# A change to a kernel

A Trainium2 kernel in Tile for eight cores. Each change is traced through the code before it is run; then its result is given, and at the end why.

## The inputs

From the reference program:

~~~python
kernel_name = 'mk_seq_preln_d1_jaxref_r4_29c9e0'
_drawn_inputs = setup_float32
def setup_float32(seed: int=0):
    np.random.seed(seed)
    _w = jnp.asarray
    def _L0_attn_setup():
        import jax, jax.numpy as jnp
        import numpy as np
        NUM_HEADS = 16
        def _l2_normalize_complex(z):
            n = jnp.sqrt(jnp.sum(jnp.abs(z) ** 2, axis=-1, keepdims=True))
            return z / n
        key = jax.random.key(0)
        k1, k2, k3, k4 = jax.random.split(key, 4)
        B, S, D = (4, 1024, 512)
        scale = 1.0 / np.sqrt(D)
        return {'x': jax.random.normal(k1, (B, S, D), dtype=jnp.float32), 'W_q': jax.random.normal(k2, (D, D), dtype=jnp.float32) * scale, 'W_kv': jax.random.normal(k3, (D, D), dtype=jnp.float32) * scale, 'W_o': jax.random.normal(k4, (D, D), dtype=jnp.float32) * scale}
    _L0_attn_in = _L0_attn_setup()
    def _L0_ffn_setup():
        import jax, jax.numpy as jnp
        import numpy as np
        B, S, H, I = (1, 64, 512, 1536)
        def _quantized_matmul(x, w, scale):
            wq = w.astype(jnp.float8_e4m3fn).astype(x.dtype)
            y = jnp.einsum('bsi,io->bso', x, wq)
            return y * scale
        key = jax.random.key(0)
        ks = jax.random.split(key, 7)
        return {'x': jax.random.normal(ks[0], (B, S, H), dtype=jnp.float32), 'gate_w': jax.random.normal(ks[1], (H, I), dtype=jnp.float32) * 0.02, 'up_w': jax.random.normal(ks[2], (H, I), dtype=jnp.float32) * 0.02, 'down_w': jax.random.normal(ks[3], (I, H), dtype=jnp.float32) * 0.02, 'gate_scale': jax.random.uniform(ks[4], (I,), dtype=jnp.float32, minval=0.5, maxval=1.5), 'up_scale': jax.random.uniform(ks[5], (I,), dtype=jnp.float32, minval=0.5, maxval=1.5), 'down_scale': jax.random.uniform(ks[6], (H,), dtype=jnp.float32, minval=0.5, maxval=1.5)}
    _L0_ffn_in = _L0_ffn_setup()
    _d = {'L0_attn_x': _L0_attn_in['x'], 'L0_attn_W_q': _L0_attn_in['W_q'], 'L0_attn_W_kv': _L0_attn_in['W_kv'], 'L0_attn_W_o': _L0_attn_in['W_o'], 'L0_ffn_gate_w': _L0_ffn_in['gate_w'], 'L0_ffn_up_w': _L0_ffn_in['up_w'], 'L0_ffn_down_w': _L0_ffn_in['down_w'], 'L0_ffn_gate_scale': _L0_ffn_in['gate_scale'], 'L0_ffn_up_scale': _L0_ffn_in['up_scale'], 'L0_ffn_down_scale': _L0_ffn_in['down_scale']}
    _x0 = _d['L0_attn_x']
    _d['L0_attn_x'] = jax.random.normal(jax.random.fold_in(jax.random.key(0), 1), (4, 512, 512), dtype=_x0.dtype)
    del _x0
    return _d
def setup_float32(seed=0):
    import zlib
    import numpy as np
    out = dict(_drawn_inputs(seed))
    spreads = {}
    factors = {}
    for name, (base, spread) in spreads.items():
        noise = np.random.default_rng([zlib.crc32(name.encode()), seed]).standard_normal(out[name].shape)
        drawn = base * np.exp(spread * noise) if base else spread * noise
        out[name] = jnp.asarray(drawn.astype(out[name].dtype))
    for name, factor in factors.items():
        out[name] = (out[name] * factor).astype(out[name].dtype)
    return out
def setup_inputs():
    return {k: jnp.asarray(v).astype(jnp.bfloat16) for k, v in setup_float32(0).items()}
~~~

## The kernel

This version passes the check below. Lines that stand in the diff are not repeated here, as marked.

~~~python
import numpy as np
from concourse import mybir
from concourse.libnrt import (
    PhysicalAddress,
    get_dma_mask_from_physical,
    logical_to_physical_core_id,
)
BF = mybir.dt.bfloat16
F32 = mybir.dt.float32
U16 = mybir.dt.uint16
I32 = mybir.dt.int32
# ... lines 12 to 20 stand in the diff
        "L0_ffn_down_scale": ("hbm",),
    }
def _bf16(a):
    import ml_dtypes
    return np.ascontiguousarray(a.astype(ml_dtypes.bfloat16))
def _constants():
    n = np.arange(32)
    re = np.zeros((32, 16))
    im = np.zeros((32, 16))
    g_rr = np.zeros((16, 32))
    g_ii = np.zeros((16, 32))
    g_x = np.zeros((16, 32))
    alt = (-1.0) ** n
    re[:, 0] = 1 / np.sqrt(32)
    im[:, 0] = alt / np.sqrt(32)
    g_rr[0] = 1 / 32
    g_ii[0] = alt / 32
    for j in range(1, 16):
        c = np.cos(2 * np.pi * j * n / 32)
        s = np.sin(2 * np.pi * j * n / 32)
        re[:, j] = np.sqrt(2 / 32) * c
        im[:, j] = -np.sqrt(2 / 32) * s
# ... lines 43 to 60 stand in the diff
def _mask(arm, src, dst):
    return get_dma_mask_from_physical(_phys(arm, src), _phys(arm, dst))
def _send(cc, arm, dst, out_ap, in_ap, sem):
    pa = PhysicalAddress.from_phys(_phys(arm, dst), node_id=arm.node_id_4)
    cc.remote_dma(
        out_ap,
        in_ap,
        remote_sem=sem,
        pid=pa.pnc,
        routing_id=pa.rid,
        dma_engine_mask=_mask(arm, arm.logical % 8, dst),
    )
def kernel(tc, ins, outs):
    nc = tc.nc
    x_d, wq_d, wkv_d, wo_d = (ins["L0_attn_" + k] for k in ("x", "W_q", "W_kv", "W_o"))
    gw_d, uw_d, dw_d = (ins["L0_ffn_" + k] for k in ("gate_w", "up_w", "down_w"))
    gs_d, us_d, ds_d = (ins["L0_ffn_" + k] for k in ("gate_scale", "up_scale", "down_scale"))
    out = outs[0]
    const_d = nc.inline_tensor(_constants(), name="const_tab")
    ET = mybir.EngineType
    with (
        tc.sbuf_pool(name="w", bufs=1) as wp,
        tc.sbuf_pool(name="work", bufs=2) as sp,
# ... lines 84 to 122 stand in the diff
        eps = wp.tile([128, 1], F32, name="eps")
        nc.vector.memset(warm[:], 0.0)
        nc.vector.memset(zero[:], 0.0)
        nc.vector.memset(eps[:], 1e-5)
        def warmup(n):
# ... lines 128 to 138 stand in the diff
                inc = cc.remote_dma_broadcast_einops(
                    dst, src, remote_sem=cc.sems[i], repeat="R p f -> S p R f"
                )
                cc.wait_inc(cc.sems[i], inc, acquire=[dst])
            st = wp.tile([128, 2, 6], F32, name="st1")
            mv = wp.tile([128, 2, 2], F32, name="mv1")
# ... lines 145 to 157 stand in the diff
                )
# ... lines 159 to 189 stand in the diff
                return ps, sq
            def norms(sq):
                pn = pt.tile([128, 256], F32, tag="tp", name="pn")
                for r in range(2):
                    nc.tensor.matmul(pn[:], lhsT=ones, rhs=sq[:, r, :], start=r == 0, stop=r == 1)
                ln = sp.tile([128, 256], F32, tag="ln", name="ln")
                rn = sp.tile([128, 256], F32, tag="rn", name="rn")
# ... lines 197 to 246 stand in the diff
                    _send(cc, arm, r + 1, carry[:], tot[:], cc.sems[3])
# ... lines 248 to 325 stand in the diff
                v, nh, sh, t = tiny("v"), tiny("nh"), tiny("sh", I32), tiny("t")
                nc.vector.tensor_scalar(out=v[:], in0=var, scalar1=1e-5, scalar2=None, op0=ALU.add)
                nc.vector.tensor_scalar(
                    out=sh[:], in0=v[:].bitcast(I32), scalar1=1, scalar2=None, op0=ALU.logical_shift_right
                )
                nc.vector.tensor_scalar(out=nh[:], in0=v[:], scalar1=-0.5, scalar2=None, op0=ALU.mult)
                nc.vector.tensor_scalar(
                    out=y.bitcast(I32), in0=sh[:], scalar1=-1.0, scalar2=float(0x5F3759DF), op0=ALU.mult, op1=ALU.add
                )
# ... lines 335 to 343 stand in the diff
                    nc.scalar.activation(out=y[:], in_=mv[:, 1:2], func=ACTF.Ln, bias=eps[:])
                    nc.scalar.activation(out=y[:], in_=y[:], func=ACTF.Exp, scale=-0.5)
# ... lines 346 to 358 stand in the diff
                    ps = pt.tile([128, 2, 128], BF, tag="tp", name="tp2")
                    for k in range(2):
                        f0 = (2 * h + k) * 128
                        nc.tensor.transpose(ps[:, k, :], xn[:, f0 : f0 + 128], ident)
                    engs[h](out=xn2T[i][:, 2 * h : 2 * h + 2, :], in_=ps[:])
            fT = [wp.tile([128, 12, 128], BF, name=f"fT{i}") for i in range(2)]
            order = [(ab, j) for j in range(3) for ab in range(4)]
            def gate_up(i, pair):
                ps = pa.tile([128, 2, 2, 128], F32, tag="acc", name="ps_f")
                for q in range(2):
                    ab, j = order[2 * pair + q]
                    for w, wall in enumerate((gall, uall)):
                        for k in range(4):
                            h, kk = divmod(k, 2)
                            nc.tensor.matmul(
                                ps[:, q, w, :],
                                lhsT=wall[j][:, 2 * ab + h, kk * 128 : (kk + 1) * 128],
                                rhs=xn2T[i][:, k, :],
# ... lines 377 to 382 stand in the diff
                    sg = sp.tile([128, 128], BF, tag=f"sg{q}", name="sg")
                    nc.scalar.activation(out=sg[:], in_=ps[:, q, 0, :], func=ACTF.Silu, scale=scT[:, c : c + 1])
                    nc.vector.scalar_tensor_tensor(
# ... lines 386 to 391 stand in the diff
                    ab, j = order[n]
                    if half is None:
                        o, rhs = ps[:].rearrange("p (h n) -> p h n", h=2), dall[:, 2 * ab : 2 * ab + 2, j * 256 : (j + 1) * 256]
                    else:
                        o, rhs = ps[:, 0:256], dall[:, 2 * ab + half, j * 256 : (j + 1) * 256]
                    nc.tensor.matmul(o, lhsT=fT[i][:, n, :], rhs=rhs, start=n == 0, stop=n == 11)
                return ps
            def finish(ps, i, n, c0, width):
# ... lines 400 to 406 stand in the diff
                        _send(cc, arm, 0, yall[n][:, r, :], mine, sem)
                    else:
                        inc = sum(bin(_mask(arm, k, 0)).count("1") for k in range(1, 8))
                        cc.wait_inc(sem, inc, acquire=[yall[n][:]])
                        nc.sync.dma_start(
# ... lines 412 to 431 stand in the diff
~~~

## The check

Each version is built for the chip and then run in the instruction-level simulator with its race detector on. The run must end, and the outputs must be finite and agree with the reference within bounds. A version can fail by a data race, a semaphore race, a deadlock, NaN or inf, wrong values, a read of memory that it has not written, or a refusal by the build. The simulator fills memory that was never written with NaN and refuses most reads of bytes that still belong to an earlier tile. Tile gives a tile its slot at its first write; tiles of one tag take their slots in the order in which the code first writes them, while other ready work may be reordered; a deadlock over slots is found when the kernel is built.

## Change 1, to the kernel above

~~~diff
--- before.py
+++ after.py
@@ -12,9 +12,13 @@
 ACTF = mybir.ActivationFunctionType
 ALU = mybir.AluOpType
 AB = ("core_a", "core_b")
+ALL = ("core_a", "core_b", "hbm")
 def input_shard_spec():
     return {
         "L0_attn_x": (AB, "hbm", None),
+        "L0_attn_W_q": (ALL, None),
+        "L0_attn_W_kv": (ALL, None),
+        "L0_attn_W_o": (ALL, None),
         "L0_ffn_gate_w": ("hbm", AB),
         "L0_ffn_up_w": ("hbm", AB),
         "L0_ffn_down_w": (AB, "hbm"),
@@ -43,18 +47,18 @@
         g_rr[j] = c / 32
         g_ii[j] = -c / 32
         g_x[j] = -s / 32
-    fwd = np.zeros((128, 128))
+    fwd = np.zeros((128, 64))
+    for h in range(2):
+        for r, m in enumerate((re, im)):
+            fwd[h * 32 : h * 32 + 32, r * 32 + h * 16 : r * 32 + h * 16 + 16] = m
     inv = np.zeros((128, 3, 128))
     for h in range(4):
-        fwd[h * 32 : h * 32 + 32, h * 16 : h * 16 + 16] = re
-        fwd[h * 32 : h * 32 + 32, 64 + h * 16 : 64 + h * 16 + 16] = im
         for half in range(2):
             r = slice(half * 64 + h * 16, half * 64 + h * 16 + 16)
             for t, g in enumerate((g_rr, g_ii, g_x)):
                 inv[r, t, h * 32 : h * 32 + 32] = g
     ones = np.kron(np.eye(8), np.ones((16, 16)))
-    ident = np.eye(128)
-    return _bf16(np.concatenate([ident, fwd, ones, inv.reshape(128, 384)], axis=1))
+    return _bf16(np.concatenate([np.eye(128), fwd, ones, inv.reshape(128, 384)], axis=1))
 def _phys(arm, rank):
     lg = arm.logical - arm.logical % 8 + rank
     return logical_to_physical_core_id(lg, arm.node_id_4 & 1, trn_type="TRN2")
@@ -84,39 +88,35 @@
         tc.psum_pool(name="pt", bufs=2) as pt,
         tc.psum_pool(name="pa", bufs=4) as pa,
         tc.psum_pool(name="po", bufs=1) as po,
-        tc.manual_schedule(engines={ET.PE, ET.Activation, ET.DVE, ET.SP}),
+        tc.manual_schedule(engines={ET.PE, ET.Activation, ET.DVE, ET.SP, ET.Pool}),
     ):
+        kvall, qall, oall = (wp.tile([128, 8, 256], BF, name=n) for n in ("kvall", "qall", "oall"))
         gall = [wp.tile([128, 8, 256], BF, name=f"gall{j}") for j in range(3)]
         uall = [wp.tile([128, 8, 256], BF, name=f"uall{j}") for j in range(3)]
         dall = wp.tile([128, 8, 768], BF, name="dall")
         carry = wp.tile([128, 4], F32, name="carry")
         yall = [wp.tile([128, 8, w], BF, name=f"yall{i}") for i, w in enumerate((512, 256, 256))]
         x_sb = wp.tile([128, 2, 512], BF, name="x_sb")
-        const = wp.tile([128, 768], BF, name="const")
-        graw = wp.tile([128, 2, 384], BF, name="graw")
-        uraw = wp.tile([128, 2, 384], BF, name="uraw")
-        draw = wp.tile([128, 3, 256], BF, name="draw")
-        wkv_sb = wp.tile([128, 4, 512], BF, name="wkv_sb")
-        wq_sb = wp.tile([128, 4, 512], BF, name="wq_sb")
-        wo_sb = wp.tile([128, 4, 512], BF, name="wo_sb")
+        const = wp.tile([128, 704], BF, name="const")
+        raw = {k: wp.tile([128, 768], BF, name="raw_" + k) for k in "gud"}
+        wraw = {k: wp.tile([64, 512], BF, name="w_" + k) for k in ("kv", "q", "o")}
         dsc = wp.tile([128, 256], BF, name="dsc")
         scl = wp.tile([24, 128], BF, name="scl")
+        ident, fwd, ones = const[:, 0:128], const[0:64, 128:192], const[:, 192:320]
+        inv = const[:, 320:704].rearrange("p (t n) -> p t n", t=3)
         nc.sync.dma_start(out=x_sb[:, 0, :], in_=x_d[0, 0:128, :])
         nc.scalar.dma_start(out=x_sb[:, 1, :], in_=x_d[0, 128:256, :])
-        nc.sync.dma_start(out=const[:, 0:256], in_=const_d[:, 0:256])
-        nc.scalar.dma_start(out=wkv_sb[:], in_=wkv_d[:, :].rearrange("(c p) d -> p c d", p=128))
-        nc.sync.dma_start(out=graw[:], in_=gw_d[:, :].rearrange("(k p) i -> p k i", p=128))
-        nc.sync.dma_start(out=const[:, 256:384], in_=const_d[:, 256:384])
-        nc.sync.dma_start(out=uraw[:], in_=uw_d[:, :].rearrange("(k p) i -> p k i", p=128))
-        nc.sync.dma_start(out=wq_sb[:], in_=wq_d[:, :].rearrange("(c p) d -> p c d", p=128))
-        nc.sync.dma_start(out=draw[:], in_=dw_d[:, :].rearrange("(j p) n -> p j n", p=128))
-        nc.sync.dma_start(out=wo_sb[:], in_=wo_d[:, :].rearrange("(c p) d -> p c d", p=128))
-        nc.sync.dma_start(out=const[:, 384:768], in_=const_d[:, 384:768])
+        nc.sync.dma_start(out=const[:, 0:192], in_=const_d[:, 0:192])
+        nc.scalar.dma_start(out=wraw["kv"][:], in_=wkv_d[:, :])
+        nc.sync.dma_start(out=wraw["q"][:], in_=wq_d[:, :])
+        nc.scalar.dma_start(out=wraw["o"][:], in_=wo_d[:, :])
+        nc.sync.dma_start(out=raw["g"][:].rearrange("p (k i) -> p k i", k=2), in_=gw_d[:, :].rearrange("(k p) i -> p k i", p=128))
+        nc.sync.dma_start(out=raw["u"][:].rearrange("p (k i) -> p k i", k=2), in_=uw_d[:, :].rearrange("(k p) i -> p k i", p=128))
+        nc.sync.dma_start(out=raw["d"][:].rearrange("p (j n) -> p j n", j=3), in_=dw_d[:, :].rearrange("(j p) n -> p j n", p=128))
+        nc.sync.dma_start(out=const[:, 192:704], in_=const_d[:, 192:704])
         nc.sync.dma_start(out=dsc[:], in_=ds_d[:].unsqueeze(0).to_broadcast([128, 256]))
         nc.sync.dma_start(out=scl[0:12, :], in_=gs_d[:].rearrange("(c p) -> c p", p=128))
         nc.sync.dma_start(out=scl[12:24, :], in_=us_d[:].rearrange("(c p) -> c p", p=128))
-        ident, fwd, ones = (const[:, i * 128 : (i + 1) * 128] for i in range(3))
-        inv = const[:, 384:768].rearrange("p (t n) -> p t n", t=3)
         nc.scalar.preload_act_table_set("natural_log_exp_and_others")
         warm = wp.tile([128, 512], BF, name="warm")
         zero = wp.tile([128, 4], F32, name="zero")
@@ -128,11 +128,11 @@
             for _ in range(n):
                 ps = pt.tile([128, 512], F32, tag="tp", name="tp")
                 nc.tensor.matmul(ps[:], lhsT=warm[:, 0:128], rhs=warm[:], start=True, stop=True)
-        warmup(11)
+        warmup(8)
         cc_cm = tc.collective(
             replica_groups=[list(range(8))],
-            shared_outs=[dall[:], carry[:], *(t[:] for t in (*gall, *uall, *yall))],
-            sems=11,
+            shared_outs=[kvall[:], qall[:], oall[:], dall[:], carry[:], *(t[:] for t in (*gall, *uall, *yall))],
+            sems=14,
         )
         with cc_cm as cc:
             def gather(dst, src, i):
@@ -145,13 +145,12 @@
             rs = wp.tile([128, 2], F32, name="rs1")
             xn = wp.tile([128, 2, 512], BF, name="xn1")
             xnT = wp.tile([128, 4, 256], BF, name="xnT")
-            for i in range(2):
+            def stats(i):
                 nc.vector.bn_stats(out=st[:, i, :], in_=x_sb[:, i, :])
                 nc.vector.bn_aggr(out=mv[:, i, :], in_=st[:, i, :])
                 nc.scalar.activation(out=rs[:, i : i + 1], in_=mv[:, i, 1:2], func=ACTF.Ln, bias=eps[:])
                 nc.scalar.activation(out=rs[:, i : i + 1], in_=rs[:, i : i + 1], func=ACTF.Exp, scale=-0.5)
-            tps = []
-            for i in range(2):
+            def apply(i):
                 nc.vector.tensor_scalar(
                     out=xn[:, i, :], in0=x_sb[:, i, :], scalar1=mv[:, i, 0:1], scalar2=rs[:, i : i + 1],
                     op0=ALU.subtract, op1=ALU.mult,
@@ -159,31 +158,73 @@
                 ps = pt.tile([128, 4, 128], BF, tag="tp", name="tp")
                 for k in range(4):
                     nc.tensor.transpose(ps[:, k, :], xn[:, i, k * 128 : (k + 1) * 128], ident)
-                tps.append(ps)
-            nc.vector.tensor_copy(out=xnT[:, :, 0:128], in_=tps[0][:])
-            nc.scalar.copy(out=xnT[:, :, 128:256], in_=tps[1][:])
-            def prep(w_sb, name, pool, tags):
-                wT = wp.tile([128, 4, 512], BF, name=name)
-                for m in range(4):
-                    ps = pool.tile([128, 2, 2, 2, 64], F32, tag=tags[m], name="ps_w")
-                    for c in range(4):
+                return ps
+            wsh = {k: wp.tile([128, 256], BF, name="wsh_" + k) for k in wraw}
+            def prep(k, tag, evac):
+                if k == "o":
+                    ps = po.tile([128, 4, 64], BF, tag=tag, name="ps_wo")
+                    for m in range(4):
+                        nc.tensor.transpose(ps[:, m, :], wraw[k][:, m * 128 : (m + 1) * 128], ident[0:64, 0:64])
+                else:
+                    ps = po.tile([128, 4, 64], F32, tag=tag, name="ps_w")
+                    for m in range(4):
                         nc.tensor.matmul(
-                            ps[:, c // 2, :, c % 2, :],
-                            lhsT=w_sb[:, c, m * 128 : (m + 1) * 128],
-                            rhs=fwd.rearrange("p (r f) -> p r f", r=2),
-                            start=True,
-                            stop=True,
+                            ps[:, m, :], lhsT=wraw[k][:, m * 128 : (m + 1) * 128], rhs=fwd, start=True, stop=True
                         )
-                    eng = nc.scalar.copy if m % 2 else nc.vector.tensor_copy
-                    eng(out=wT[:, m, :], in_=ps[:].rearrange("p a b c d -> p (a b c d)"))
-                return wT
-            def project(wT, g):
+                evac(out=wsh[k][:], in_=ps[:].rearrange("p a b -> p (a b)"))
+            stats(0)
+            stats(1)
+            t0 = apply(0)
+            prep("kv", "o0", nc.scalar.copy)
+            t1 = apply(1)
+            prep("q", "o1", nc.scalar.copy)
+            nc.vector.tensor_copy(out=xnT[:, :, 0:128], in_=t0[:])
+            nc.vector.tensor_copy(out=xnT[:, :, 128:256], in_=t1[:])
+            prep("o", "o0", nc.scalar.copy)
+            gather(kvall[:], wsh["kv"][:], 0)
+            gather(qall[:], wsh["q"][:], 1)
+            gather(oall[:], wsh["o"][:], 2)
+            qt = {k: [wp.tile([128, 768], BF, name=n + k) for n in ("ex_", "mg_", "t_", "q_")] for k in "gud"}
+            def quantize(k, step):
+                ex, mg, t, q = qt[k]
+                if step == 0:
+                    nc.vector.tensor_scalar(
+                        out=ex[:].bitcast(U16), in0=raw[k][:].bitcast(U16), scalar1=0x7F80, scalar2=None, op0=ALU.bitwise_and
+                    )
+                elif step == 1:
+                    nc.vector.tensor_scalar(
+                        out=mg[:], in0=ex[:], scalar1=2.0**-6, scalar2=24.0, op0=ALU.max, op1=ALU.mult
+                    )
+                elif step == 2:
+                    nc.vector.tensor_tensor(out=t[:], in0=raw[k][:], in1=mg[:], op=ALU.add)
+                elif step == 3:
+                    o, a, b = q[:], t[:], mg[:]
+                    if k != "d":
+                        o = o.rearrange("p (j k i) -> p j k i", j=3, k=2)
+                        a, b = (v.rearrange("p (k j i) -> p j k i", j=3, k=2) for v in (a, b))
+                    nc.vector.tensor_tensor(out=o, in0=a, in1=b, op=ALU.subtract)
+                else:
+                    q3 = q[:].rearrange("p (j n) -> p j n", j=3)
+                    nc.vector.tensor_tensor(
+                        out=q3, in0=q3, in1=dsc[:].unsqueeze(1).to_broadcast([128, 3, 256]), op=ALU.mult
+                    )
+            for step in range(4):
+                for k in "gu":
+                    quantize(k, step)
+            for step in range(5):
+                quantize("d", step)
+            def gather_gu(which, j):
+                dst, k, sem = (gall, "g", 4) if which == 0 else (uall, "u", 7)
+                gather(dst[j][:], qt[k][3][:, j * 256 : (j + 1) * 256], sem + j)
+            gather_gu(0, 0)
+            warmup(7)
+            def project(wall, g):
+                w4 = wall[:, 4 * g : 4 * g + 4, :].rearrange("p r (m i f) -> p r m i f", m=4, i=2)
                 ps = pa.tile([128, 2, 256], F32, tag="acc", name="ps")
                 for r in range(2):
-                    f0 = g * 256 + r * 128
                     for k in range(4):
                         nc.tensor.matmul(
-                            ps[:, r, :], lhsT=wT[:, k, f0 : f0 + 128], rhs=xnT[:, k, :], start=k == 0, stop=k == 3
+                            ps[:, r, :], lhsT=w4[:, :, k, r, :], rhs=xnT[:, k, :], start=k == 0, stop=k == 3
                         )
                 sq = sp.tile([128, 2, 256], BF, tag="sq", name="sq")
                 nc.scalar.activation(out=sq[:], in_=ps[:], func=ACTF.Square)
@@ -197,50 +238,33 @@
                 nc.scalar.activation(out=ln[:], in_=pn[:], func=ACTF.Ln)
                 nc.scalar.activation(out=rn[:], in_=ln[:], func=ACTF.Exp, scale=-0.5)
                 return rn
-            qt = {}
-            def magic(raw, name):
-                src = raw[:].rearrange("p a b -> p (a b)")
-                ex, mg, t = (wp.tile([128, 768], BF, name=k + name) for k in ("ex_", "mg_", "t_"))
-                nc.vector.tensor_scalar(
-                    out=ex[:].bitcast(U16), in0=src.bitcast(U16), scalar1=0x7F80, scalar2=None, op0=ALU.bitwise_and
-                )
-                nc.vector.tensor_scalar(out=mg[:], in0=ex[:], scalar1=2.0**-6, scalar2=24.0, op0=ALU.max, op1=ALU.mult)
-                qt[name] = (src, mg, t, wp.tile([128, 768], BF, name="q_" + name))
-            def round1(eng, name):
-                src, mg, t, _ = qt[name]
-                eng.tensor_tensor(out=t[:], in0=src, in1=mg[:], op=ALU.add)
-            def round2(eng, name, perm=False, scale=None):
-                _, mg, t, q = qt[name]
-                o, a, b = q[:], t[:], mg[:]
-                if perm:
-                    o = o.rearrange("p (j k i) -> p j k i", j=3, k=2)
-                    a, b = (v.rearrange("p (k j i) -> p j k i", j=3, k=2) for v in (a, b))
-                eng.tensor_tensor(out=o, in0=a, in1=b, op=ALU.subtract)
-                if scale is not None:
-                    q3 = q[:].rearrange("p (j n) -> p j n", j=3)
-                    eng.tensor_tensor(
-                        out=q3, in0=q3, in1=scale[:].unsqueeze(1).to_broadcast([128, 3, 256]), op=ALU.mult
-                    )
-                return q
-            wkvT = prep(wkv_sb, "wkvT", pa, ["acc"] * 4)
-            magic(graw, "g")
-            round1(nc.vector, "g")
-            gq = round2(nc.vector, "g", perm=True)
-            magic(uraw, "u")
-            kv = [project(wkvT, 0), project(wkvT, 1)]
-            gather(gall[0][:], gq[:, 0:256], 4)
-            round1(nc.gpsimd, "u")
             tot = wp.tile([128, 4], F32, name="tot")
             kn = [wp.tile([128, 2, 256], BF, name=f"kn{g}") for g in range(2)]
             cs = [wp.tile([128, 2, 256], BF, name=f"cs{g}") for g in range(2)]
             qn = [wp.tile([128, 2, 256], BF, name=f"qn{g}") for g in range(2)]
-            rns = [norms(kv[g][1]) for g in range(2)]
-            for g in range(2):
+            def keys(g, kv):
+                rn = norms(kv[1])
                 for r in range(2):
                     nc.vector.scalar_tensor_tensor(
-                        out=kn[g][:, r, :], in0=kv[g][0][:, r, :], scalar=1.0, in1=rns[g][:],
+                        out=kn[g][:, r, :], in0=kv[0][:, r, :], scalar=1.0, in1=rn[:],
                         op0=ALU.mult, op1=ALU.mult, accum_out=tot[:, 2 * g + r : 2 * g + r + 1],
                     )
+            def queries(g, qp):
+                rn = norms(qp[1])
+                nc.vector.tensor_tensor(
+                    out=qn[g][:], in0=qp[0][:], in1=rn[:].unsqueeze(1).to_broadcast([128, 2, 256]), op=ALU.mult
+                )
+            def scan(g):
+                for r in range(2):
+                    nc.vector.tensor_tensor_scan(
+                        out=cs[g][:, r, :], data0=kn[g][:, r, :], data1=kn[g][:, r, :], initial=0.0, op0=ALU.add, op1=ALU.bypass
+                    )
+            kv0 = project(kvall, 0)
+            kv1 = project(kvall, 1)
+            keys(0, kv0)
+            q0 = project(qall, 0)
+            keys(1, kv1)
+            q1 = project(qall, 1)
             for arm in tc.SwitchCoreId([ET.Pool]):
                 r = arm.logical % 8
                 if r % 2 == 0:
@@ -248,78 +272,64 @@
                     _send(cc, arm, r, carry[:], zero[:], cc.sems[3])
                 m = _mask(arm, r - r % 2, r)
                 cc.wait_inc(cc.sems[3], bin(m).count("1"), acquire=[carry[:]])
-            uq = round2(nc.gpsimd, "u", perm=True)
-            wqT = prep(wq_sb, "wqT", po, ["o0", "o1", "o0", "o1"])
-            magic(draw, "d")
-            qp = [project(wqT, g) for g in range(2)]
-            gather(uall[0][:], uq[:, 0:256], 7)
+            gather_gu(1, 0)
             for j in range(1, 3):
-                gather(gall[j][:], gq[:, j * 256 : (j + 1) * 256], 4 + j)
-                gather(uall[j][:], uq[:, j * 256 : (j + 1) * 256], 7 + j)
-            round1(nc.gpsimd, "d")
-            dq = round2(nc.gpsimd, "d", scale=dsc)
-            gather(dall[:], dq[:], 2)
-            woT = wp.tile([128, 4, 512], BF, name="woT")
-            def wo_t(m):
-                ps = po.tile([128, 512], BF, tag=f"o{m % 2}", name="tpw")
-                for c in range(4):
-                    nc.tensor.transpose(ps[:, c * 128 : (c + 1) * 128], wo_sb[:, c, m * 128 : (m + 1) * 128], ident)
-                nc.scalar.copy(out=woT[:, m, :], in_=ps[:])
-            def scan(g):
-                for r in range(2):
-                    nc.vector.tensor_tensor_scan(
-                        out=cs[g][:, r, :], data0=kn[g][:, r, :], data1=kn[g][:, r, :], initial=0.0, op0=ALU.add, op1=ALU.bypass
-                    )
+                gather_gu(0, j)
+                gather_gu(1, j)
+            gather(dall[:], qt["d"][3][:], 10)
             scan(0)
+            queries(0, q0)
             scan(1)
-            rns = []
-            for g in range(2):
-                rns.append(norms(qp[g][1]))
-                nc.vector.tensor_tensor(
-                    out=qn[g][:], in0=qp[g][0][:], in1=rns[g][:].unsqueeze(1).to_broadcast([128, 2, 256]), op=ALU.mult
-                )
-            for m in range(4):
-                wo_t(m)
+            queries(1, q1)
             pss = pt.tile([128, 24], BF, tag="tp", name="pss")
             nc.tensor.transpose(pss[:], scl[:], ident[0:24, 0:24])
             scT = wp.tile([128, 24], F32, name="scT")
             nc.scalar.copy(out=scT[:], in_=pss[:])
-            warmup(8)
+            warmup(4)
             vT = [wp.tile([128, 2, 2, 128], BF, name=f"vT{i}") for i in range(2)]
             x1 = [wp.tile([128, 512], F32, name=f"x1_{i}") for i in range(2)]
             xn2T = [wp.tile([128, 4, 128], BF, name=f"xn2T{i}") for i in range(2)]
-            wos = []
-            def values(i):
+            wos, prods, vps = [None, None], {}, [None, None]
+            def products(i, g):
                 tk = slice(i * 128, (i + 1) * 128)
-                ps = [pa.tile([128, 2, 128], F32, tag="acc", name="ps_v") for _ in range(2)]
-                po_ = po.tile([128, 512], F32, tag=f"o{i}", name="ps_o")
-                nc.tensor.matmul(po_[:], lhsT=ident, rhs=x_sb[:, i, :], start=True, stop=False)
-                for g in range(2):
-                    c = sp.tile([128, 2, 128], BF, tag=f"cc{g}", name="cc")
-                    for r in range(2):
-                        nc.vector.tensor_scalar(
-                            out=c[:, r, :], in0=cs[g][:, r, tk], scalar1=carry[:, g * 2 + r : g * 2 + r + 1],
-                            scalar2=None, op0=ALU.add,
+                c = sp.tile([128, 2, 128], BF, tag=f"cc{g}", name="cc")
+                for r in range(2):
+                    nc.vector.tensor_scalar(
+                        out=c[:, r, :], in0=cs[g][:, r, tk], scalar1=carry[:, g * 2 + r : g * 2 + r + 1],
+                        scalar2=None, op0=ALU.add,
+                    )
+                pr = sp.tile([128, 2, 2, 128], BF, tag=f"pr{g}", name="pr")
+                for a in range(2):
+                    nc.vector.tensor_tensor(
+                        out=pr[:, a, :, :], in0=c[:], in1=qn[g][:, a, tk].unsqueeze(1).to_broadcast([128, 2, 128]),
+                        op=ALU.mult,
+                    )
+                prods[i, g] = pr
+            def inverse(i, g):
+                if g == 0:
+                    vps[i] = [pa.tile([128, 2, 128], F32, tag="acc", name="ps_v") for _ in range(2)]
+                pr = prods[i, g]
+                for n, (a, b, t) in enumerate(((0, 0, 0), (1, 1, 1), (0, 1, 2), (1, 0, 2))):
+                    for h in range(2):
+                        rows = slice(h * 64, h * 64 + 64)
+                        nc.tensor.matmul(
+                            vps[i][h][:, g, :], lhsT=inv[rows, t, :], rhs=pr[rows, a, b, :], start=n == 0, stop=n == 3
                         )
-                    pr = sp.tile([128, 2, 2, 128], BF, tag=f"pr{g}", name="pr")
-                    for a in range(2):
-                        nc.vector.tensor_tensor(
-                            out=pr[:, a, :, :], in0=c[:], in1=qn[g][:, a, tk].unsqueeze(1).to_broadcast([128, 2, 128]),
-                            op=ALU.mult,
-                        )
-                    for n, (a, b, t) in enumerate(((0, 0, 0), (1, 1, 1), (0, 1, 2), (1, 0, 2))):
-                        for h in range(2):
-                            rows = slice(h * 64, h * 64 + 64)
-                            nc.tensor.matmul(
-                                ps[h][:, g, :], lhsT=inv[rows, t, :], rhs=pr[rows, a, b, :], start=n == 0, stop=n == 3
-                            )
+            def evacuate_values(i, engs):
                 for h in range(2):
-                    nc.scalar.copy(out=vT[i][:, h, :, :], in_=ps[h][:])
+                    engs[h](out=vT[i][:, h, :, :], in_=vps[i][h][:])
+            def residual_in(i):
+                wos[i] = po.tile([128, 512], F32, tag=f"o{i}", name="ps_o")
+                nc.tensor.matmul(wos[i][:], lhsT=ident, rhs=x_sb[:, i, :], start=True, stop=False)
+            def project_out(i):
                 for n, (h, g) in enumerate(((0, 0), (0, 1), (1, 0), (1, 1))):
                     nc.tensor.matmul(
-                        po_[:], lhsT=vT[i][:, h, g, :], rhs=woT[:, 2 * g + h, :], start=False, stop=n == 3
-                    )
-                wos.append(po_)
+                        wos[i][:].rearrange("p (r f) -> p r f", r=8),
+                        lhsT=vT[i][:, h, g, :],
+                        rhs=oall[:].rearrange("p r (m f) -> p r m f", m=4)[:, :, 2 * g + h, :],
+                        start=False,
+                        stop=n == 3,
+                    )
             def tiny(name, dt=F32):
                 return sp.tile([128, 1], dt, tag=name, name=name)
             def newton_rsqrt(y, var):
@@ -335,9 +345,8 @@
                 for _ in range(3):
                     nc.vector.scalar_tensor_tensor(out=t[:], in0=y, scalar=nh[:], in1=y, op0=ALU.mult, op1=ALU.mult)
                     nc.vector.scalar_tensor_tensor(out=y, in0=t[:], scalar=1.5, in1=y, op0=ALU.add, op1=ALU.mult)
-            def residual_norm(i):
-                st, mv = sp.tile([128, 6], F32, tag="st", name="st"), sp.tile([128, 2], F32, tag="mv", name="mv")
-                y = tiny("y")
+            def stats2(i):
+                st, mv, y = sp.tile([128, 6], F32, tag="st", name="st"), sp.tile([128, 2], F32, tag="mv", name="mv"), tiny("y")
                 nc.vector.bn_stats(out=st[:], in_=wos[i][:])
                 nc.vector.bn_aggr(out=mv[:], in_=st[:])
                 if i == 0:
@@ -346,13 +355,15 @@
                     nc.scalar.preload_act_table_set("silu_and_others")
                 else:
                     newton_rsqrt(y[:], mv[:, 1:2])
-                nc.scalar.copy(out=x1[i][:], in_=wos[i][:])
+                return mv, y
+            def apply2(i, mv, y):
                 xn = sp.tile([128, 512], BF, tag="xn2", name="xn2")
                 for h in range(2):
                     w = slice(h * 256, h * 256 + 256)
                     nc.vector.tensor_scalar(
                         out=xn[:, w], in0=wos[i][:, w], scalar1=mv[:, 0:1], scalar2=y[:], op0=ALU.subtract, op1=ALU.mult
                     )
+                nc.scalar.copy(out=x1[i][:], in_=wos[i][:])
                 return xn
             def transpose2(i, xn, engs):
                 for h in range(2):
@@ -377,6 +388,8 @@
                                 start=k == 0,
                                 stop=k == 3,
                             )
+                return ps
+            def activate(i, pair, ps):
                 for q in range(2):
                     ab, j = order[2 * pair + q]
                     c = 3 * ab + j
@@ -386,6 +399,8 @@
                         out=fT[i][:, 2 * pair + q, :], in0=ps[:, q, 1, :], scalar=scT[:, 12 + c : 13 + c], in1=sg[:],
                         op0=ALU.mult, op1=ALU.mult,
                     )
+            def ffn_in(i, pair):
+                activate(i, pair, gate_up(i, pair))
             def down(i, tag, half=None):
                 ps = po.tile([128, 512], F32, tag=tag, name="ps_d")
                 for n in range(12):
@@ -400,7 +415,7 @@
                 w = slice(c0, c0 + width)
                 mine = yall[n][:, 0, :]
                 nc.vector.tensor_tensor(out=mine, in0=ps[:, :width], in1=x1[i][:, w], op=ALU.add)
-                sem = cc.sems[(0, 1, 10)[n]]
+                sem = cc.sems[11 + n]
                 for arm in tc.SwitchCoreId([ET.Pool, ET.SP]):
                     r = arm.logical % 8
                     if r:
@@ -412,20 +427,37 @@
                             out=out[:, :, :].rearrange("b (h i p) f -> p (b h) i f", h=2, i=2)[:, :, i, w],
                             in_=yall[n][:],
                         )
-            values(0)
-            values(1)
-            xn0 = residual_norm(0)
+            residual_in(0)
+            residual_in(1)
+            products(0, 0)
+            inverse(0, 0)
+            products(0, 1)
+            inverse(0, 1)
+            evacuate_values(0, (nc.scalar.copy, nc.vector.tensor_copy))
+            project_out(0)
+            products(1, 0)
+            inverse(1, 0)
+            ln0 = stats2(0)
+            products(1, 1)
+            inverse(1, 1)
+            xn0 = apply2(0, *ln0)
             transpose2(0, xn0, (nc.vector.tensor_copy, nc.vector.tensor_copy))
-            xn1 = residual_norm(1)
-            for p in range(6):
-                gate_up(0, p)
-                if p == 2:
-                    transpose2(1, xn1, (nc.scalar.copy, nc.scalar.copy))
-            gate_up(1, 0)
+            evacuate_values(1, (nc.scalar.copy, nc.scalar.copy))
+            ps = gate_up(0, 0)
+            project_out(1)
+            activate(0, 0, ps)
+            ffn_in(0, 1)
+            xn1 = apply2(1, *stats2(1))
+            ffn_in(0, 2)
+            ffn_in(0, 3)
+            transpose2(1, xn1, (nc.scalar.copy, nc.scalar.copy))
+            ffn_in(0, 4)
+            ffn_in(0, 5)
+            ffn_in(1, 0)
             d0 = down(0, "o0")
-            gate_up(1, 1)
+            ffn_in(1, 1)
             finish(d0, 0, 0, 0, 512)
             for p in range(2, 6):
-                gate_up(1, p)
+                ffn_in(1, p)
             finish(down(1, "o1", 0), 1, 1, 0, 256)
             finish(down(1, "o0", 1), 1, 2, 256, 256)
~~~

### Trace

1. Hunks in order.
   - Spec: W_q, W_kv, W_o row-sharded eight ways (64 rows per core).
   - Constants: `fwd` becomes 128x64, table width 704.
   - Setup: Pool joins the manual schedule. Tiles kvall/qall/oall, `raw`, `wraw` and new const slices appear; `sems=14`.
   - Early body: `stats`, `apply`, `prep` (tags o0/o1), three weight gathers, `quantize` all on DVE, `project` from gathered weights.
   - Middle: `keys`/`queries`/`scan` reordered; Pool's gathers reordered.
   - Attention output: `products`, `inverse`, `evacuate_values`, `residual_in`, `project_out` replace `values`.
   - Norm/FFN: `stats2`/`apply2`, `gate_up`/`activate` split; `finish` uses `cc.sems[11 + n]`; a new final order.

2. Constant columns. ident 0:128, fwd 128:192, ones 192:320, inv 320:704; 128+64+128+384 = 704, matching the tile `[128, 704]`. Loads cover 0:192 and 192:704, so every byte read is written. `fwd` is `const[0:64,128:192]`: rows 0..31 hold head 0 and rows 32..63 head 1, and column is r*32+h*16+j. Rows 64..127 are zero and not read.

3. Do the shard order and rank agree? `ALL` is core_a, core_b, hbm, so block index is 2*ab+hbm. The output view `"b (h i p) f -> p (b h) i f"` and `wall[j][:, 2 * ab + h, ...]` use rank 2*ab+h as well. Rank R therefore holds rows 64R..64R+63, heads 2R and 2R+1.

4. Weight algebra. `prep` makes `ps[:, m, :]` = W[rows, m*128..]^T times fwd, K=64, output [128,64]. So wsh column is m*64+r*32+h*16+j.
   In `project`, `"p r (m i f) -> p r m i f"` with m=4, i=2 leaves f=32. `w4[:, :, k, r, :]` is [128,4,32], 128 columns: output row c*32+h*16+j, head 8g+2c+h. For g=1, c=3, h=1 that is head 15. The old row, (c%2)*64+h*16+j with four heads per chunk, gives the same head order. `ones` in blocks of 16 and `inv` in 64-row halves still match.
   The stationary operand now has two free dims (step 256 count 4, step 1 count 32). Partition comes from dim 0, and later dims are element steps inside the row, which is the form the Trainium skill's SBUF page gives for operands. Last address: 7*256+3*64+32+31 = 2047, inside 8*256.

5. W_o. `nc.tensor.transpose(ps[:, m, :], wraw[k][:, m*128:...], ident[0:64,0:64])` takes [64,128] to [128,64], BF into BF; each slice is 64 contiguous two-byte elements, so the word pairs are aligned. oall[p, r, m*64+f] = W_o[r*64+f, m*128+p]. `project_out` reads [:, :, 2g+h, :], [128,8,64], into `wos` seen as 8x64, column r*64+f. This equals old woT[:, 2g+h, n].

6. PSUM slots: pt 2, pa 4, po two tags with one each: 8 banks. Does po cycle? First writes: kv o0, q o1, o o0, residual 0 o0, residual 1 o1, down o0, down o1, down o0. The third waits on ACT's kv copy, which needs the kv matmuls, issued before. `down(0,"o0")` waits on apply2(0)'s copy, issued well before. The last waits on finish(d0)'s DVE add, issued before. No cycle.
   pa: kv0, kv1, q0, q1 fill four. vps[0] takes the slots freed by keys; vps[1] those freed by queries, all issued before `products(0, 0)`. gate_up(0,0) takes vps[0][0], freed by `evacuate_values(0, ...)`. In pt, warmup(7) needs t0/t1 released by the two DVE copies, issued earlier.

7. Accumulation bits. Could opening `residual_in` early let another `start=True` clear its bits? The clear covers one bank; o0 and o1 are held by wos until read, and nothing else writes there. In `inverse`, g=0 closes at n=3 before g=1 starts in the same bank; the two h row tiles own separate tiles. In `prep`, each m is a single complete matmul, so a later clear removes bits, not data. project's r groups are sequential. Closed.

8. Pool in manual order. Queue from the first gather on: gathers kv, q, o, gall0, carry switch, uall0, gall1, uall1, gall2, uall2, dall, finishes. Suppose every `cc.wait_inc` blocks Pool.
   Gather 0 needs wsh from PE/ACT, with no Pool predecessor. gall0 needs DVE quantize; DVE has only the memsets, norm, xnT and quantization before it. The carry needs `tot` from keys, needing kvall, whose wait precedes it on Pool. q0's PE work between needs qall, also earlier.
   Does the neighbour dependency loop? An odd core waits for its even partner's send; the partner sends after gathers 0,1,2,4, for which the odd core has already issued its own part before waiting. Closed. First read of uall is in gate_up(0,0), long after the carry, and no earlier Pool entry needs it.

9. Semaphores. Gathers: 0,1,2 weights; 3 carry; 4..6 gall; 7..9 uall; 10 dall; 11..13 finish. Fourteen indices 0..13, each used by one transfer set, `sems=14`. The old 0, 1 and 2 users (finish and dall) were moved, so no index is met by two. kvall, qall, oall are in `shared_outs`, and each is named in `acquire=[dst]` before `project` or `project_out` reads it. The body start of `gather` is left out; its call shape is unchanged.

10. Quantization. ex, mg, t, q per k in order 0,1,2,3; u and g alternate and d follows. `raw` is filled as (k i) with k=2, i=384; step 3 reads "(k j i)" and writes "(j k i)", so slice j*256 holds k*128+i, what gate_up reads as `kk*128`. d is j n, scaled at step 4 by dsc. All are SBUF operands on DVE; steps 2 to 4 round to BF on each write, as on GpSimd before for u and d. Names are distinct.

11. Rotating SBUF tags, two buffers. sq: q0 reuses kv0's after norms in keys(0), which precedes project q0; q1 follows keys(1). rn: queries(0) reuses keys(0)'s. cc and pr per g are used twice each. No third holder waits on later work.

12. Activation sets. Ln/Exp of norms are all issued before stats2(0), whose branch ends with the silu preload; i=1 uses newton on DVE. Later ACT work is copies and Silu.

13. Same-bank reads. apply2 has DVE then ACT read wos[i]; the order is swapped, and Tile serialises two engines on one bank. evacuate_values(0) uses two engines on two different banks. x1[0] is written before finish(d0) reads it.

14. Last trips: project_out(1) sits between gate_up(0,0) and activate(0,0). It needs vT[1] by ACT copies, issued before; ACT does not wait for activate there. transpose2(1) after ffn_in(0,3) reads xn1 from apply2(1), whose wos[1] is complete by then. Closed.

15. Weighing. No fault follows from a printed line. The riskiest new access is the strided stationary read of kvall; its bytes are ordered by `cc.wait_inc(cc.sems[i], inc, acquire=[dst])`, and its index map agrees with the constants. The second is Pool's fixed order, closed by step 8. The forecast is a pass, with remaining doubt about the builder's acceptance of the two-dim stationary operand.

Verdict before the run: it passes the check (chance of passing: 83 in 100).

### Result

The version was refused by the build.

~~~text
AssertionError: matmul: the stationary operand (lhsT) lowers to [[2048, 128], [256, 4], [1, 32]], which must be a [K, M] pattern with exactly one free dimension (got 3 dims including the partition dim); slice or rearrange lhsT so its free dims merge (the compiler back end: "RHS AP can only have one free dimension")
~~~

## Trying a fix

The message says that lhsT lowers to `[[2048, 128], [256, 4], [1, 32]]`, two free dimensions where a stationary operand may have one. 2048 is a row of kvall or qall, 8 times 256. `w4[:, :, k, r, :]` takes 32 adjacent columns from each of four gathered ranks, and step 256 is not 1 times 32, so the dimensions cannot merge. The change's `w4` line in `project` set this off; the former wT held those 128 columns contiguously. A repair must place the 32 features of a rank 256/32 = 8 elements apart, so that rank and feature merge into step 8, count 128. The evacuation in `prep` can store column f*8 + m*2 + r without touching the gather or adding matmuls. The W_o share stays as it is, since `project_out` reads it as the moving operand.

~~~diff
--- before.py
+++ after.py
@@ -172,5 +172,8 @@
                             ps[:, m, :], lhsT=wraw[k][:, m * 128 : (m + 1) * 128], rhs=fwd, start=True, stop=True
                         )
-                evac(out=wsh[k][:], in_=ps[:].rearrange("p a b -> p (a b)"))
+                o, v = wsh[k][:], ps[:].rearrange("p a b -> p (a b)")
+                if k != "o":
+                    o, v = o.rearrange("p (f c) -> p c f", c=8), v.rearrange("p (c f) -> p c f", c=8)
+                evac(out=o, in_=v)
             stats(0)
             stats(1)
@@ -220,10 +223,10 @@
             warmup(7)
             def project(wall, g):
-                w4 = wall[:, 4 * g : 4 * g + 4, :].rearrange("p r (m i f) -> p r m i f", m=4, i=2)
+                w4 = wall[:, 4 * g : 4 * g + 4, :].rearrange("p r (f c) -> p (r f) c", c=8)
                 ps = pa.tile([128, 2, 256], F32, tag="acc", name="ps")
                 for r in range(2):
                     for k in range(4):
                         nc.tensor.matmul(
-                            ps[:, r, :], lhsT=w4[:, :, k, r, :], rhs=xnT[:, k, :], start=k == 0, stop=k == 3
+                            ps[:, r, :], lhsT=w4[:, :, 2 * k + r], rhs=xnT[:, k, :], start=k == 0, stop=k == 3
                         )
                 sq = sp.tile([128, 2, 256], BF, tag="sq", name="sq")
~~~

The operand becomes [[2048, 128], [8, 128]], one free dimension, and output row c*32 + h*16 + j is unchanged. Every column of wsh is still written once, and the largest offset is 7*256 + 31*8 + 7 = 2047. No tile or slot is added. The new risks are the merge of (r f) inside rearrange and the strided ScalarE write. A later fault hidden by the refusal, in values or in the collective, weighs more than either. Chance of passing: 82 in 100.

The patched version passed the check.

The run confirms that the build accepts `[[2048, 128], [8, 128]]` and that the outputs agree; the patched version was not run on a chip. The patch cures the fault: the same 128 columns reach the array in the same order. It gives up contiguous weight reads and the contiguous write in `prep` for kv and q. The step of 8 is not the only repair, although the try says that a repair must use it: another place to mend is `project`, with one matmul of 32 stationary columns per rank.

## Why change 1 failed

The deciding rule comes from the build's message: a stationary operand is a [K, M] pattern with exactly one free dimension. Before the change `prep` evacuated into a local `wT`, and `project` sliced it as `wT[:, k, f0 : f0 + 128]`, so the rule was met. A moving operand may have two free dims: `oall[:].rearrange("p r (m f) -> p r m f", m=4)[:, :, 2 * g + h, :]` stands in the patched version.

On a chip. The build refuses this version, so no program exists and nothing reaches a chip.

The trace in hindsight. Step 4 went wrong. It derived the right pattern and then accepted it because "later dims are element steps inside the row". That SBUF rule is about how later dims are addressed; how many of them a stationary operand may have is a separate question. Step 15 left this operand as the remaining doubt and still forecast a pass. What was printed: every lhsT in the earlier kernel is a single contiguous run, such as `wT[:, k, f0 : f0 + 128]` or `wall[j][:, 2 * ab + h, kk * 128 : (kk + 1) * 128]`, while multi-dim views appear only as `rhs` or output. The weight load on the Trainium skill's TensorE page counts columns with one column step. These are hints; the message supplies the full rule.

Step 8 supposed that `cc.wait_inc` blocks Pool; by default it executes nothing, and later accesses to the acquired buffers wait. Its conclusion of no cycle is unaffected. Step 9 says that the start of the body of `gather` is left out; the body is printed whole, because the diff's context ends with `def gather(dst, src, i):` where the listing goes on with `inc = cc.remote_dma_broadcast_einops(`. Nothing in the forecast rested on it.

To carry over. When a change gives a matmul a new lhsT view, for example one taken from a gathered tile without a copy, write out its [step, count] list and check that the free dims merge into one.
